# Reordering the end-of-batch work across the tensor, scalar and vector queues: next-batch transposes, the last expert products, the fourth first-pass score block and split second-norm statistics

A Trainium2 kernel in raw Bass, reviewed for correctness before it was run.

## The reference

~~~python
import numpy as np
import jax
import jax.numpy as jnp
def _softmax(x, axis=-1):
    return jax.nn.softmax(x, axis=axis)
def _gelu(x):
    return jax.nn.gelu(x, approximate=True)
def _silu(x):
    return jax.nn.silu(x)
def _sigmoid(x):
    return jax.nn.sigmoid(x)
def _layernorm(x, axis=-1, eps=1e-05):
    m = jnp.mean(x, axis=axis, keepdims=True)
    v = jnp.var(x, axis=axis, keepdims=True)
    return (x - m) / jnp.sqrt(v + eps)
def _scatter_add(tgt, idx, src, axis=0):
    return tgt.at[idx].add(src)
def _segment_sum(src, seg, n):
    return jax.ops.segment_sum(src, seg, n)
kernel_name = 'mk_flamingo_gated_d1_seqx_r4_33381a'
def setup_inputs(seed: int=0):
    np.random.seed(seed)
    _w = jnp.asarray
    def _rec_inputs():
        import jax
        import jax.numpy as jnp
        _rk = jax.random.key(seed)
        x = -0.0002928 + 1 * jax.random.normal(jax.random.fold_in(_rk, 1), (8, 512, 256), jnp.float32)
        _lenS = 512 - jax.random.randint(jax.random.fold_in(_rk, 7), (8,), 0, max(1, 512 // 4) + 1, jnp.int32)
        _lenS2 = 512 - jax.random.randint(jax.random.fold_in(_rk, 8), (8,), 0, max(1, 512 // 4) + 1, jnp.int32)
        _ctx_1024P = jax.random.normal(jax.random.fold_in(_rk, 11), (8, 16, 256), jnp.float32)
        _ctx_1024c = jax.random.dirichlet(jax.random.fold_in(_rk, 511), 0.3 * jnp.ones((16,), jnp.float32), (8, 512))
        _ctx_1024t = jnp.einsum('bsk,bkd->bsd', _ctx_1024c, _ctx_1024P)
        _ctx_1024t = _ctx_1024t * jax.lax.rsqrt(jnp.mean(jnp.square(_ctx_1024t)) + 1e-12) * 0.953939
        ctx_1024 = -1.39393e-06 + 0.999914 * (_ctx_1024t + 0.3 * jax.random.normal(jax.random.fold_in(_rk, 611), (8, 512, 256), jnp.float32))
        _g = jax.random.normal(jax.random.fold_in(_rk, 9001), (2, 1), jnp.float32)
        _g = jnp.sign(_g) * jnp.maximum(jnp.abs(_g), 1.0) + (_g == 0) * 1.0
        g_xattn = _g[0]
        g_ffn = _g[1]
        return (x, ctx_1024, g_xattn, g_ffn)
    x, ctx_1024, g_xattn, g_ffn = _rec_inputs()
    def _L0_xattn_setup():
        import jax, jax.numpy as jnp
        import numpy as np
        D_MODEL = 256
        N_HEADS = 16
        D_K = D_MODEL // N_HEADS
        WINDOW = 64
        B, S = (1, 1024)
        key = jax.random.key(seed)
        ks = jax.random.split(key, 11)
        sc = 1.0 / np.sqrt(D_MODEL)
        inp = {'query': jax.random.normal(ks[0], (B, S, D_MODEL), jnp.float32), 'key': jax.random.normal(ks[1], (B, S, D_MODEL), jnp.float32), 'value': jax.random.normal(ks[2], (B, S, D_MODEL), jnp.float32), 'Wq': jax.random.normal(ks[3], (D_MODEL, D_MODEL), jnp.float32) * sc, 'bq': jax.random.normal(ks[4], (D_MODEL,), jnp.float32) * 0.01, 'Wk': jax.random.normal(ks[5], (D_MODEL, D_MODEL), jnp.float32) * sc, 'bk': jax.random.normal(ks[6], (D_MODEL,), jnp.float32) * 0.01, 'Wv': jax.random.normal(ks[7], (D_MODEL, D_MODEL), jnp.float32) * sc, 'bv': jax.random.normal(ks[8], (D_MODEL,), jnp.float32) * 0.01, 'Wo': jax.random.normal(ks[9], (D_MODEL, D_MODEL), jnp.float32) * sc, 'bo': jax.random.normal(ks[10], (D_MODEL,), jnp.float32) * 0.01}
        return inp
    _L0_xattn_all = _L0_xattn_setup()
    _L0_xattn_in = {k: v for k, v in _L0_xattn_all.items() if k in ('Wq', 'bq', 'Wk', 'bk', 'Wv', 'bv', 'Wo', 'bo')}
    del _L0_xattn_all
    def _L0_ffn_setup():
        import jax, jax.numpy as jnp
        import numpy as np
        TOP_K = 2
        key = jax.random.key(seed)
        k1, k2, k3 = jax.random.split(key, 3)
        B, S, H, E = (4, 512, 256, 8)
        x = jax.random.normal(k1, (B, S, H), dtype=jnp.float32)
        gate_w = jax.random.normal(k2, (E, H), dtype=jnp.float32) / np.sqrt(H)
        gate_b = jnp.zeros((E,), dtype=jnp.float32)
        expert_w = jax.random.normal(k3, (E, H, H), dtype=jnp.float32) / np.sqrt(H)
        expert_b = jnp.zeros((E, H), dtype=jnp.float32)
        return {'x': x, 'gate_w': gate_w, 'gate_b': gate_b, 'expert_w': expert_w, 'expert_b': expert_b}
    _L0_ffn_all = _L0_ffn_setup()
    _L0_ffn_in = {k: v for k, v in _L0_ffn_all.items() if k in ('gate_w', 'gate_b', 'expert_w', 'expert_b')}
    del _L0_ffn_all
    return {'x': x, 'ctx_1024': ctx_1024, 'g_xattn': g_xattn, 'g_ffn': g_ffn, 'L0_xattn_Wq': _L0_xattn_in['Wq'], 'L0_xattn_bq': _L0_xattn_in['bq'], 'L0_xattn_Wk': _L0_xattn_in['Wk'], 'L0_xattn_bk': _L0_xattn_in['bk'], 'L0_xattn_Wv': _L0_xattn_in['Wv'], 'L0_xattn_bv': _L0_xattn_in['bv'], 'L0_xattn_Wo': _L0_xattn_in['Wo'], 'L0_xattn_bo': _L0_xattn_in['bo'], 'L0_ffn_gate_w': _L0_ffn_in['gate_w'], 'L0_ffn_gate_b': _L0_ffn_in['gate_b'], 'L0_ffn_expert_w': _L0_ffn_in['expert_w'], 'L0_ffn_expert_b': _L0_ffn_in['expert_b']}
def reference(x, ctx_1024, g_xattn, g_ffn, L0_xattn_Wq, L0_xattn_bq, L0_xattn_Wk, L0_xattn_bk, L0_xattn_Wv, L0_xattn_bv, L0_xattn_Wo, L0_xattn_bo, L0_ffn_gate_w, L0_ffn_gate_b, L0_ffn_expert_w, L0_ffn_expert_b):
    import jax
    import jax.numpy as jnp
    def _L0_xattn_ref(query, key, value, Wq, bq, Wk, bk, Wv, bv, Wo, bo):
        import jax, jax.numpy as jnp
        import numpy as np
        D_MODEL = 256
        N_HEADS = 16
        D_K = D_MODEL // N_HEADS
        WINDOW = 64
        B, S = (1, 1024)
        b, s, _ = query.shape
        def proj(x, W, bias):
            return (x @ W.T + bias).reshape(b, s, N_HEADS, D_K).transpose(0, 2, 1, 3)
        q = proj(query, Wq, bq)
        k = proj(key, Wk, bk)
        v = proj(value, Wv, bv)
        scores = jnp.einsum('bhqd,bhkd->bhqk', q, k) / np.sqrt(D_K)
        i = jnp.arange(s)[:, None]
        j = jnp.arange(s)[None, :]
        keep = (jnp.abs(i - j) <= WINDOW) & (j <= i)
        scores = jnp.where(keep[None, None], scores, -jnp.inf)
        attn = jax.nn.softmax(scores, axis=-1)
        out = jnp.einsum('bhqk,bhkd->bhqd', attn, v)
        out = out.transpose(0, 2, 1, 3).reshape(b, s, D_MODEL)
        return out @ Wo.T + bo
    def _L0_ffn_ref(x, gate_w, gate_b, expert_w, expert_b):
        import jax, jax.numpy as jnp
        import numpy as np
        TOP_K = 2
        gates = jax.nn.softmax(jnp.einsum('bsh,eh->bse', x, gate_w) + gate_b, axis=-1)
        top_gates, top_idx = jax.lax.top_k(gates, TOP_K)
        expert_out = jnp.einsum('bsh,eoh->bseo', x, expert_w) + expert_b
        selected = jnp.take_along_axis(expert_out, top_idx[..., None], axis=2)
        return (selected * top_gates[..., None]).sum(axis=2)
    x = x + jnp.tanh(g_xattn[0]) * _L0_xattn_ref(_layernorm(x, axis=-1), ctx_1024, ctx_1024, L0_xattn_Wq, L0_xattn_bq, L0_xattn_Wk, L0_xattn_bk, L0_xattn_Wv, L0_xattn_bv, L0_xattn_Wo, L0_xattn_bo)
    x = x + jnp.tanh(g_ffn[0]) * _L0_ffn_ref(_layernorm(x, axis=-1), L0_ffn_gate_w, L0_ffn_gate_b, L0_ffn_expert_w, L0_ffn_expert_b)
    return x
_drawn_inputs = setup_inputs
def setup_inputs(seed=0):
    import zlib
    import numpy as np
    out = dict(_drawn_inputs(seed))
    spreads = {'L0_ffn_gate_b': (0.0, 0.1), 'L0_ffn_expert_b': (0.0, 0.1)}
    factors = {'L0_xattn_bq': 5.884, 'L0_xattn_bk': 64.0, 'L0_xattn_bo': 3.989, 'L0_xattn_bv': 2.77}
    for name, (base, spread) in spreads.items():
        noise = np.random.default_rng([zlib.crc32(name.encode()), seed]).standard_normal(out[name].shape)
        drawn = base * np.exp(spread * noise) if base else spread * noise
        out[name] = jnp.asarray(drawn.astype(out[name].dtype))
    for name, factor in factors.items():
        out[name] = (out[name] * factor).astype(out[name].dtype)
    return out
~~~

## The kernel before

This version passed the check below.

Parts that the change does not touch are left out, as marked.

~~~python
from contextlib import ExitStack
import concourse.bass as bass
from concourse import mybir
F32 = mybir.dt.float32
F16 = mybir.dt.float16
ALU = mybir.AluOpType
ACT = mybir.ActivationFunctionType
AX = mybir.AxisListType
P = 128
BLK = 64
EPS = 1e-5
WS = 64.0
MASKED = -61440.0
ONEHOT = 32768.0
def flamingo_layer(nc, x, ctx_in, g_xattn, g_ffn, Wq, bq, Wk, bk, Wv, bv, Wo, bo,
                   gate_w, gate_b, expert_w, expert_b, out):
    B, S, D = x.shape
    E = gate_w.shape[0]
    H = 16
    DK = D // H
    TP = S // P
    KC = D // P
    HH = H // KC
    NB = S // BLK
    V1 = DK + 1
    NEB = E * D // 512
    QS = WS * DK ** -0.5
    SC = WS * WS
    KW = BLK + S
    assert D == 2 * P and S == 4 * P and DK == 16 and E == 8 and P == 2 * BLK
    with ExitStack() as stack:
        def sb(name, shape, dt=F32):
            return stack.enter_context(nc.sbuf_tensor(name, shape, dt))
        def sem(name):
            return stack.enter_context(nc.semaphore(name))
# ... lines 36 to 105 left out
        ps = stack.enter_context(nc.psum_tensor("ps", [P, 8, 512], F32))
# ... lines 107 to 127 left out
        s_pl = [sem("probs_lo_pool"), sem("probs_lo_vector")]
        s_av, s_a = sem("av_product"), sem("att_done")
        s_at, s_ah, s_al = sem("att_transposed"), sem("attT_hi"), sem("attT_lo")
        s_wo, s_x1 = sem("wo_product"), sem("x1_done")
        s_mv2, s_y2 = sem("stats2"), sem("y2_done")
        s_yt, s_yh, s_yl = sem("y2_transposed"), sem("y2T_hi"), sem("y2T_lo")
# ... lines 134 to 140 left out
        s_add = sem("vector_added")
        c_st1, c_st2, s_rd = sem("vector_stats1"), sem("vector_stats2"), sem("vector_denominators")
        c_gate = sem("vector_gate_chain")
        c_ln1, c_ln2, c_cmp, c_fin = sem("pool_norm1"), sem("pool_norm2"), sem("pool_compare"), sem("pool_final")
        def after(eng, s, value):
            if not (isinstance(value, int) and value <= 0):
                eng.wait_ge(s, value)
        tmp = e_in[:, :, :, :].rearrange("p (u b) q d -> p u b (q d)", u=2)
# ... lines 149 to 161 left out
        WK, WQ, WV, WO = range(4)
        FIRST_BANKS = (4, 5, 6, 7)
        MAX_BANKS = (2, 7)
        LAST_BANKS = (0, 1, 4, 5, 6, 7)
        def expert_bank(j, t, e):
            return LAST_BANKS[(NEB * t + e) % len(LAST_BANKS)] if isinstance(j, int) and j == B - 1 else e % 2
        PASSES = [(0, 0), (0, 1), (1, 0)]
        NPREP = 4 + KC * NEB + 1
        def prep_bank(n):
            return n if n < 4 else 0 if n == 4 else n % 2
        IDENT_MADE, KEYS_MADE, QUERIES_MADE, POOL_CONSTS = 2, 9, 11, 17
        STACKED = 1 + 3 * KC + 3
        block = stack.enter_context(nc.Block())
        @block.sync
        def _(sp):
# ... lines 177 to 200 left out
            def stack_k(i):
                after(sp, s_st, 2 * TP * i)
                if isinstance(i, int) and i == 0:
                    sp.wait_ge(s_zr, 1)
                    sp.wait_ge(s_kop, 5)
# ... lines 206 to 224 left out
            def store(j, t, last=False):
                if t == 2 or last and t == 3:
                    sp.wait_ge(s_add, E * (j + 1) + E * (t - 2))
                else:
                    sp.wait_ge(s_fin, 3 * j + (3, 4, 0, 5)[t])
                sp.dma_start(tok(out, j)[:, t, :], acc[:, t, :]).then_inc(n_out, 16)
            def batch(i, experts, more):
                max_rows(i, 0)
                if more:
                    load_next(i)
                max_rows(i, 1)
                if experts:
                    store(i - 1, 0)
                    store(i - 1, 1)
                if more:
                    stack_k(i + 1)
                    stack_q(i + 1)
                if experts:
                    store(i - 1, 2)
                if more:
                    shift_v(i + 1)
                if experts:
# ... lines 247 to 261 left out
        def _(pe):
# ... lines 263 to 282 left out
            def transpose(bank, src, k, done):
                for t in range(TP):
                    mm = pe.transpose(ps[:, bank, t * P:(t + 1) * P], src[:, t, k * P:(k + 1) * P], ident[:, :])
                mm.then_inc(done, 1)
            def y1_transposes(i, k):
                pe.wait_ge(s_y1, TP * (i + 1))
                transpose(6 + k, y1, k, s_xt)
            def ctx_transposes(i, k):
                pe.wait_ge(n_ctx, 16 * (i + 1))
                transpose(4 + k, c_in, k, s_ct)
# ... lines 293 to 335 left out
            def experts(j, t, e):
                if t == 2 and e >= 2:
                    pe.wait_ge(s_add, E * j + 2 * (e - 1))
                elif t == 3 and e < 2:
                    pe.wait_ge(s_add, E * j + 2 * (e + 3))
                else:
                    pe.wait_ge(s_ma, 3 * NEB * j + NEB * min(t, 2) + e + 1)
                if t == 0 and e == 0:
                    pe.wait_ge(s_ls, j + 1)
                expert_product(t, e, e % 2)
# ... lines 346 to 358 left out
            def expert_product(t, e, bank):
# ... lines 360 to 365 left out
                mm.then_inc(s_mo, 1)
            def first_pass(i, g):
                c, hq = divmod(g, 4)
                bank = FIRST_BANKS[g % 4]
# ... lines 370 to 388 left out
            def second_pass(i, u):
                c, half = divmod(u, 2)
                if u % TP == 0:
                    pe.wait_ge(n_mr[u // TP], 32 * (i + 1))
                if u >= 2:
                    pe.wait_ge(s_pf, 2 * TP * i + u - 1)
                for hh in range(HH):
                    for par in range(2):
                        h, b = HH * half + hh, 2 * c + par
                        col = (2 * hh + par) * BLK
                        mm = pe.matmul(ps[:, 2 + 2 * (u % 2) + col // 512, col % 512:col % 512 + BLK],
                                       window(h, b), q_block(h, b), start=True, stop=True)
                mm.then_inc(s_st, 1)
            def values(i, u):
                c, half = divmod(u, 2)
                pe.wait_ge(s_pl[u % 2], TP * i + u // 2 + 1)
                if u == 0:
                    pe.wait_ge(n_v2, 32 * (i + 1))
                if u == 1:
                    pe.wait_ge(s_ml, 2 * (i + 1))
                if u >= 2:
                    pe.wait_ge(s_a, 2 * TP * i + u - 1)
                for hh in range(HH):
                    for n, (a, b) in enumerate(PASSES):
                        mm = pe.matmul(ps[:, 6 + half, hh * 2 * V1:(hh + 1) * 2 * V1],
                                       pr[:, u % 3, a, hh * P:(hh + 1) * P], vv[:, b, :, c, HH * half + hh, :],
                                       start=n == 0, stop=n == 2)
                mm.then_inc(s_av, 1)
            def output_projection(i):
                pe.wait_ge(s_al, KC * (i + 1))
                by_token(2, attT, WO, s_wo)
            def gate_logits(i, with_experts):
                pe.wait_ge(s_yl, KC * (i + 1))
                if with_experts:
                    pe.wait_ge(s_ma, 3 * NEB * i + 1)
                else:
                    pe.wait_ge(s_wl, NPREP)
                for t in range(TP):
                    n = 0
                    for k in range(KC):
                        for a, w in PASSES:
                            mm = pe.matmul(ps[:, 0, t * E:(t + 1) * E], y2T[:, a, k, t * P:(t + 1) * P],
                                           gwT[:, w, k, :], start=n == 0, stop=n == 5)
                            n += 1
                mm.then_inc(s_lg, 1)
            def batch(i, with_experts, more):
                def expert(t, e):
                    if with_experts:
                        experts(i - 1, t, e)
                if not with_experts:
                    for g in range(4):
                        first_pass(i, g)
                expert(0, 0)
                expert(0, 1)
                for g in range(4, 4 * TP):
                    first_pass(i, g)
                    if not with_experts and g in (12, 14):
                        prep(g // 2 - 1)
                    if g == 4 and with_experts:
                        gates_transposed(i - 1)
                    if g == 6 and with_experts:
                        gate_bias(i - 1)
                    if g == 8:
                        expert(0, 2)
                    if g == 11:
                        max_transposes(i, 0)
                        expert(0, 3)
                    if g == 13:
                        expert(1, 0)
                    if g == 15:
                        expert(1, 1)
                if not with_experts:
                    prep(7)
                    prep(8)
                max_transposes(i, 1)
                second_pass(i, 0)
                expert(1, 2)
                second_pass(i, 1)
                expert(1, 3)
                for u in range(2 * TP):
                    if u + 2 < 2 * TP:
                        second_pass(i, u + 2)
                    if u in (0, 1, 2, 4):
                        expert(2, (0, 1, 2, 4).index(u))
                    if u >= 6:
                        expert(3, u - 6)
                    values(i, u)
                if more:
                    pe.wait_ge(s_a, 2 * TP * (i + 1) - 1)
                    y1_transposes(i + 1, 0)
                    ctx_transposes(i + 1, 0)
                pe.wait_ge(s_a, 2 * TP * (i + 1))
                for k in range(KC):
                    transpose(2 + k, att, k, s_at)
                if more:
                    y1_transposes(i + 1, 1)
                    ctx_transposes(i + 1, 1)
                expert(3, 2)
                output_projection(i)
                if more:
                    project_k(i + 1)
                    project_q(i + 1)
                if not with_experts:
                    for n in range(9, NPREP):
                        prep(n)
                pe.wait_ge(s_y2, TP * (i + 1))
                for k in range(KC):
                    transpose(2 + k, y2, k, s_yt)
                expert(3, 3)
                if more:
                    project_v(i + 1, 0)
                gate_logits(i, with_experts)
                if more:
                    project_v(i + 1, 1)
                    for g in range(4):
                        first_pass(i + 1, g)
            pe.wait_ge(s_pc, IDENT_MADE)
            for k in range(KC):
                ctx_transposes(0, k)
            prep(WK)
            prep(WQ)
            for k in range(KC):
                y1_transposes(0, k)
            pe.wait_ge(s_wl, WK + 1)
            project_k(0)
            pe.wait_ge(s_wl, WQ + 1)
            project_q(0)
            prep(WV)
            prep(WO)
            prep(4)
            pe.wait_ge(s_wl, WV + 1)
            for half in range(2):
                project_v(0, half)
            pe.wait_ge(s_wl, WO + 1)
            pe.wait_ge(s_bl, 1)
            n = 0
            for k in range(KC):
                for a, b in PASSES:
                    mm = pe.matmul(ps[:, 1, 0:D], bv_p[:, a, k, :], wT[:, b, WO, k, :], start=n == 0, stop=n == 5)
                    n += 1
            mm.then_inc(s_bp, 1)
            batch(0, False, True)
            pe.wait_ge(s_pc, POOL_CONSTS)
            pe.wait_ge(n_eb3, 48)
            with pe.Fori(1, B - 1) as i:
                batch(i, True, True)
            batch(B - 1, True, False)
            for n in range(TP * NEB):
                last_experts(n)
                if n == 3:
                    gates_transposed(B - 1)
                if n == 4:
                    gate_bias(B - 1)
        @block.scalar
        def _(act):
            def high(dst, src, ready, count, done, scale=1.0, bias=0.0):
                act.wait_ge(ready, count)
                act.activation(dst, src, ACT.Identity, scale=scale, bias=bias).then_inc(done, 1)
            with nc.allow_non_contiguous_dma(reason="256 biases into their partitions, once"):
                for n, src in ((1, bk), (0, bq)):
                    for j in range(KC):
                        act.dma_start(qkb[:, n, j:j + 1],
                                      src[j * P:(j + 1) * P].rearrange("(h d a) -> d h a", d=DK, a=1)).then_inc(n_c, 16)
                act.dma_start(bv_c[:, :], bv.rearrange("(k p) -> p k", p=P)).then_inc(n_c, 16)
            def prep_high(n):
# ... lines 554 to 558 left out
                else:
                    eb, k = divmod(n - 5, KC)
                    high(eT[:, 0, k, eb * 512:(eb + 1) * 512], ps[:, prep_bank(n), :], s_wt, n + 1, s_wh, scale=WS)
            def y1_high(i):
                for k in range(KC):
                    high(y1T[:, 0, k, :], ps[:, 6 + k, :], s_xt, KC * i + k + 1, s_xh)
# ... lines 565 to 581 left out
            def q_high(i):
                for j in range(KC):
                    high(qs[:, 0, j, :], ps[:, 6 + j, :], s_q, KC * i + j + 1, s_qh, bias=qkbs[:, 0, j:j + 1])
            def v_high(i, q):
                if q == 0:
                    after(act, s_av, 2 * TP * i)
                high(vv[:, 0, 1, 2 * q:2 * q + 2, :, 0:DK], ps[:, 6 + q, :].rearrange("p (t h d) -> p t h d", t=2, h=H),
                     s_v, 2 * i + q + 1, s_vh)
            def copy_gates(j):
                act.wait_ge(s_gT, j + 1)
                act.activation(g3T[:, :], ps[0:3 * E, 2, :].bitcast(F16)[:, 0:S], ACT.Copy).then_inc(s_gc, 1)
            def max_high(i, half):
                cols = slice(half * 2 * P, (half + 1) * 2 * P)
                high(mxT[:, 0, cols], ps[0:H, MAX_BANKS[half], cols], s_mt, 2 * i + half + 1, s_mh, scale=1.0 / SC)
            def exponentials(i, u):
                act.wait_ge(s_st, 2 * TP * i + u + 1)
                if u >= 3:
                    act.wait_ge(s_av, 2 * TP * i + u - 2)
                src = ps[:, 2 + 2 * (u % 2):4 + 2 * (u % 2), :].rearrange("p b c -> p (b c)")
                act.activation(pr[:, u % 3, 0, :], src, ACT.Exp, scale=1.0 / SC).then_inc(s_ph, 1)
                if u >= 2:
                    act.wait_ge(s_pl[u % 2], TP * i + u // 2)
                act.activation(pf[:, u % 2, :], src, ACT.Exp, scale=1.0 / SC).then_inc(s_pf, 1)
            def batch(i, with_experts, more):
                def expert(t, e):
                    if with_experts:
                        experts(i - 1, t, e)
                if with_experts:
                    copy_gates(i - 1)
                for e in range(3):
                    expert(0, e)
                max_high(i, 0)
                expert(0, 3)
                expert(1, 0)
                expert(1, 1)
                if not with_experts:
                    for n in range(5, 9):
                        prep_high(n)
                max_high(i, 1)
                exponentials(i, 0)
                expert(1, 2)
                exponentials(i, 1)
                expert(1, 3)
                for u in range(2, 2 * TP):
                    exponentials(i, u)
                expert(3, 0)
                expert(3, 1)
                for k in range(KC):
                    high(attT[:, 0, k, :], ps[:, 2 + k, :], s_at, KC * i + k + 1, s_ah)
                if more:
                    y1_high(i + 1)
                    ctx_high(i + 1)
                expert(3, 2)
                if more:
                    k_high(i + 1)
                    q_high(i + 1)
                expert(3, 3)
                if not with_experts:
                    for n in range(9, NPREP):
                        prep_high(n)
                for k in range(KC):
                    high(y2T[:, 0, k, :], ps[:, 2 + k, :], s_yt, KC * i + k + 1, s_yh)
                if more:
                    v_high(i + 1, 0)
                act.wait_ge(s_ls, i + 1)
                act.activation(ex[:, :, :], ls[:, :, :], ACT.Exp).then_inc(s_ex, 1)
                if more:
                    v_high(i + 1, 1)
            ctx_high(0)
            prep_high(WK)
            prep_high(WQ)
            act.wait_ge(s_pc, KEYS_MADE)
            key_rows(lambda to, rows: act.activation(to, rows, ACT.Copy), 1, 1, 0)
            y1_high(0)
            act.wait_ge(s_sb, 2)
            k_high(0)
            q_high(0)
            for n in (WV, WO, 4):
                prep_high(n)
            act.wait_ge(s_bw, 1)
            act.activation(bv_p[:, 0, :, :], bv_w[:, :, :], ACT.Identity).then_inc(s_bh, 1)
            for q in range(2):
                v_high(0, q)
            act.wait_ge(n_s, 80)
            act.activation(tg[:, 0:2], g_in[:, :], ACT.Tanh).then_inc(s_tg, 1)
            act.activation(ebp[:, 0, :], eb_in[:, :], ACT.Identity).then_inc(s_ebh, 1)
            batch(0, False, True)
            with act.Fori(1, B - 1) as i:
                batch(i, True, True)
            batch(B - 1, True, False)
            copy_gates(B - 1)
            for t in range(2):
                for e in range(NEB):
                    experts(B - 1, t, e)
        @block.vector
        def _(dve):
            class Chain:
                def __init__(self, s, per):
                    self.s, self.per, self.n = s, per, 0
                def begin(self, i):
                    self.i, self.n = i, 0
                def link(self, ins):
                    ins.then_inc(self.s, 1)
                    self.n += 1
                    dve.wait_ge(self.s, self.i * self.per + self.n)
                def end(self):
                    assert self.n == self.per, (self.n, self.per)
            gate_chain = Chain(c_gate, 9)
            def low(dst, src, hi, ready, count, done, scale=1.0, bias=None):
                dve.wait_ge(ready, count)
                if bias is not None:
                    dve.scalar_tensor_tensor(dst, src, bias, hi, ALU.add, ALU.subtract).then_inc(done, 1)
                elif scale != 1.0:
                    dve.scalar_tensor_tensor(dst, src, scale, hi, ALU.mult, ALU.subtract).then_inc(done, 1)
                else:
                    dve.tensor_tensor(dst, src, hi, ALU.subtract).then_inc(done, 1)
            def prep_low(n):
                if n < 4:
                    low(wT[:, 1, n, :, :].rearrange("p k o -> p (k o)"), ps[:, prep_bank(n), :],
                        wT[:, 0, n, :, :].rearrange("p k o -> p (k o)"), s_wh, n + 1, s_wl, scale=QS if n == WQ else WS)
                elif n == 4:
                    low(gwT[:, 1, :, :].rearrange("p k o -> p (k o)"), ps[:, 0, 0:KC * E],
                        gwT[:, 0, :, :].rearrange("p k o -> p (k o)"), s_wh, n + 1, s_wl, scale=WS)
                else:
                    eb, k = divmod(n - 5, KC)
                    low(eT[:, 1, k, eb * 512:(eb + 1) * 512], ps[:, prep_bank(n), :],
                        eT[:, 0, k, eb * 512:(eb + 1) * 512], s_wh, n + 1, s_wl, scale=WS)
            def norm_statistics(i):
                dve.wait_ge(n_x, 16 * (i + 1))
                for t in range(TP):
                    a = dve.bn_stats(st1[:, t, :], x_in[:, t, :])
                a.then_inc(c_st1, 1)
                dve.wait_ge(s_pc, 1)
                dve.wait_ge(c_st1, i + 1)
                for t in range(TP):
                    a = dve.bn_aggr(mv1[:, t, :], st1[:, t, :])
                a.then_inc(s_mv1, 1)
            def normalise(src, mv, rs, dst, done):
                for t in range(TP):
                    dve.tensor_scalar(dst[:, t, :], src[:, t, :], mv[:, t, 0:1], rs[:, t:t + 1],
                                      ALU.subtract, ALU.mult).then_inc(done, 1)
            def first_norm(i):
                after(dve, s_xt, KC * i)
                dve.wait_ge(s_rs1, i + 1)
                normalise(x_in, mv1, rs1, y1, s_y1)
            def second_norm(i):
                after(dve, s_yt, KC * i)
                dve.wait_ge(s_rs2, i + 1)
                normalise(res, mv2, rs2, y2, s_y2)
            def second_statistics(i):
                dve.wait_ge(s_x1, 2 * (i + 1))
                for t in range(TP):
                    a = dve.bn_stats(st2[:, t, :], res[:, t, :])
                a.then_inc(c_st2, 1)
                dve.wait_ge(s_pc, 1)
                dve.wait_ge(c_st2, i + 1)
                for t in range(TP):
                    a = dve.bn_aggr(mv2[:, t, :], st2[:, t, :])
                a.then_inc(s_mv2, 1)
            def y1_low(i):
                for k in range(KC):
                    low(y1T[:, 1, k, :], ps[:, 6 + k, :], y1T[:, 0, k, :], s_xh, KC * i + k + 1, s_xl)
            def ctx_low(i):
                for k in range(KC):
                    low(cT[:, 1, k, :], ps[:, 4 + k, :], cT[:, 0, k, :], s_ch, KC * i + k + 1, s_cl)
            def maximum(i, g):
                c, hq = divmod(g, 4)
                dve.wait_ge(s_sc, 4 * TP * i + g + 1)
                dve.tensor_reduce(mx[:, c, 4 * hq:4 * hq + 4], ps[:, FIRST_BANKS[g % 4], :].rearrange("p (h k) -> p h k", h=4),
                                  AX.X, ALU.max).then_inc(s_mx, 1)
            def gates(i, more):
                gate_chain.begin(i)
                link = gate_chain.link
                dve.wait_ge(s_lg, i + 1)
                link(dve.scalar_tensor_tensor(lg[:, :, :], ps[:, 0, 0:TP * E].rearrange("p (t e) -> p t e", e=E), 1.0 / WS,
                                              gb_b[:, :].unsqueeze(1).to_broadcast([P, TP, E]), ALU.mult, ALU.add))
                link(dve.tensor_reduce(lmx[:, :], lg[:, :, :], AX.X, ALU.max))
                dve.tensor_tensor(ls[:, :, :], lg[:, :, :], lmx[:, :].unsqueeze(2).to_broadcast([P, TP, E]),
                                  ALU.subtract).then_inc(s_ls, 1)
                dve.wait_ge(s_ex, i + 1)
                mine = ex[:, :, :].unsqueeze(3).to_broadcast([P, TP, E, E])
                other = ex[:, :, :].unsqueeze(2).to_broadcast([P, TP, E, E])
                dve.tensor_tensor(gtw[:, :, :, :], other, mine, ALU.is_gt)
                dve.tensor_tensor(geq[:, :, :, :], other, mine, ALU.is_equal).then_inc(s_geq, 1)
                link(dve.tensor_reduce(esum[:, :], ex[:, :, :], AX.X, ALU.add))
                link(dve.reciprocal(erec[:, :], esum[:, :]))
                dve.tensor_scalar(erec[:, :], erec[:, :], tg[:, 1:2], None, ALU.mult).then_inc(c_gate, 1)
                gate_chain.n += 1
                if more:
                    v_low(i + 1, 1)
                    maximum(i + 1, 0)
                dve.wait_ge(s_cmp, i + 1)
                link(dve.tensor_reduce(rank[:, :, :], gtw[:, :, :, :], AX.X, ALU.add))
                link(dve.scalar_tensor_tensor(gsel[:, :, :], rank[:, :, :], 1.5, ex[:, :, :], ALU.is_lt, ALU.mult))
                link(dve.tensor_tensor(gt[:, :, :], gsel[:, :, :], erec[:, :].unsqueeze(2).to_broadcast([P, TP, E]),
                                       ALU.mult))
                dve.tensor_scalar(gs[:, :, :], gt[:, :, :], 1.0 / WS, None, ALU.mult)
                dve.tensor_copy(g3[:, :, 0:E], gt[:, :, :])
                link(dve.tensor_copy(g3[:, :, E:2 * E], gt[:, :, :]))
                dve.tensor_tensor(g3[:, :, 2 * E:3 * E], gt[:, :, :], g3[:, :, 0:E], ALU.subtract).then_inc(s_g, 1)
                gate_chain.end()
            def start_acc(j):
                dve.wait_ge(n_out, 16 * TP * j + 16)
                for q in range(2):
# ... lines 786 to 799 left out
            def normalise_att(i, u):
                c, half = divmod(u, 2)
                o = ps[:, 6 + half, 0:HH * 2 * V1].rearrange("p (h r v) -> p h r v", h=HH, r=2)
                dve.wait_ge(s_av, 2 * TP * i + u + 1)
                dve.reciprocal(rden[:, half, :], o[:, :, 1, DK]).then_inc(s_rd, 1)
                dve.wait_ge(s_rd, 2 * TP * i + u + 1)
                for r in range(2):
                    rows = slice(r * BLK, (r + 1) * BLK)
                    a = dve.tensor_tensor(
                        att[rows, c, half * P:(half + 1) * P].rearrange("p (h d) -> p h d", h=HH),
                        o[rows, :, r, 0:DK],
                        rden[rows, half, :].unsqueeze(2).to_broadcast([BLK, HH, DK]), ALU.mult)
                a.then_inc(s_a, 1)
            def max_low(i, half):
                cols = slice(half * 2 * P, (half + 1) * 2 * P)
                low(mxT[:, 1, cols], ps[0:H, MAX_BANKS[half], cols], mxT[:, 0, cols], s_mh, 2 * i + half + 1, s_ml,
                    scale=1.0 / SC)
            def probs_low(i, u):
                if u >= 3:
                    dve.wait_ge(s_av, 2 * TP * i + u - 2)
                low(pr[:, u % 3, 1, :], pf[:, 1, :], pr[:, u % 3, 0, :], s_pf, 2 * TP * i + u + 1, s_pl[1])
            def experts(j, t, e):
                first = E * j + E * (t - 2) + 2 * e
                dve.wait_ge(s_mo, TP * NEB * j + NEB * t + e + 1)
                for q in range(2):
                    if e + q:
                        dve.wait_ge(s_add, first + q)
                    else:
                        dve.wait_ge(s_ac, 2 * j + 2)
                    dve.scalar_tensor_tensor(acc[:, t, :], ps[:, expert_bank(j, t, e), q * D:(q + 1) * D],
                                             gs[:, t, 2 * e + q:2 * e + q + 1], acc[:, t, :],
                                             ALU.mult, ALU.add).then_inc(s_add, 1)
            def batch(i, with_experts, more):
                for g in range(1 if with_experts else 0, 4 * TP):
                    maximum(i, g)
                    if with_experts and g == 7:
                        start_acc(i - 1)
                    if g == 11:
                        max_low(i, 0)
                    if not with_experts and g > 12:
                        prep_low(g - 8)
                if not with_experts:
                    prep_low(8)
                max_low(i, 1)
                for u in range(2 * TP):
                    if u % 2:
                        probs_low(i, u)
                    if u >= 1:
                        normalise_att(i, u - 1)
                    if more and u == 0:
                        norm_statistics(i + 1)
                    if more and u == 2:
                        first_norm(i + 1)
                    if with_experts and u in (1, 2, 4, 5):
                        experts(i - 1, 2, (1, 2, 4, 5).index(u))
                normalise_att(i, 2 * TP - 1)
                for k in range(KC):
                    low(attT[:, 1, k, :], ps[:, 2 + k, :], attT[:, 0, k, :], s_ah, KC * i + k + 1, s_al)
                if more:
                    y1_low(i + 1)
                    ctx_low(i + 1)
                dve.wait_ge(s_res, i + 1)
                for q in range(2):
                    dve.wait_ge(s_wo, 2 * i + q + 1)
                    r = res[:, 2 * q:2 * q + 2, :].rearrange("p t d -> p (t d)")
                    dve.scalar_tensor_tensor(r, ps[:, 2 + q, :], tg[:, 2:3], r, ALU.mult, ALU.add).then_inc(s_x1, 1)
                second_statistics(i)
                if more:
                    k_low(i + 1)
                second_norm(i)
                if more:
                    q_low(i + 1)
                if not with_experts:
                    for n in range(9, NPREP):
                        prep_low(n)
                for k in range(KC):
                    low(y2T[:, 1, k, :], ps[:, 2 + k, :], y2T[:, 0, k, :], s_yh, KC * i + k + 1, s_yl)
                if more:
                    v_low(i + 1, 0)
                gates(i, more)
            dve.memset(zrow[:, :], 0.0).then_inc(s_zr, 1)
            dve.memset(vv[:, 0, 1, :, :, DK:V1], WS)
            dve.memset(vv[:, 1, 1, :, :, DK:V1], 0.0)
            dve.memset(bv_w[:, :, :], 0.0).then_inc(s_bz, 1)
            dve.memset(vv[0:BLK, :, 0, 0, :, :], 0.0)
            dve.memset(acc[:, 0, 0:1], 0.0).then_inc(n_out, 16)
            dve.wait_ge(s_pc, KEYS_MADE)
            key_rows(dve.tensor_copy, 0, 0, 2)
            key_rows(dve.tensor_copy, 0, 1, 1)
            key_rows(dve.tensor_copy, 1, 0, 1)
            norm_statistics(0)
            ctx_low(0)
            first_norm(0)
            prep_low(WK)
            dve.wait_ge(n_c, 80)
            dve.tensor_scalar(qkbs[:, 1, :], qkb[:, 1, :], WS, None, ALU.mult).then_inc(s_sb, 1)
            dve.tensor_scalar(qkbs[:, 0, :], qkb[:, 0, :], QS, None, ALU.mult).then_inc(s_sb, 1)
            prep_low(WQ)
            dve.tensor_copy(k_op[:, :].rearrange("p (h c) -> p h c", h=H)[:, :, 0:BLK],
                            tmpl_k[:, 2, :].unsqueeze(1).to_broadcast([P, H, BLK])).then_inc(s_kop, 1)
            dve.wait_ge(s_pc, QUERIES_MADE)
            dve.tensor_copy(q_op[:, :, :].rearrange("p h (b q) -> p (h b) q", q=BLK),
                            tmpl_q[:, :].unsqueeze(1).to_broadcast([P, H * NB, BLK])).then_inc(s_qop, 1)
            y1_low(0)
            dve.wait_ge(s_sb, 2)
            k_low(0)
            q_low(0)
            dve.wait_ge(s_bz, 1)
            dve.tensor_tensor(bv_w[:, :, :], bv_w[:, :, :], bv_c[:, :].unsqueeze(2).to_broadcast([P, KC, P]),
                              ALU.add).then_inc(s_bw, 1)
            for n in (WV, WO, 4):
                prep_low(n)
            dve.wait_ge(s_bh, 1)
            dve.tensor_tensor(bv_p[:, 1, :, :], bv_w[:, :, :], bv_p[:, 0, :, :], ALU.subtract).then_inc(s_bl, 1)
            for q in range(2):
                v_low(0, q)
            dve.wait_ge(s_tg, 1)
# ... lines 917 to 933 left out
        def _(pool):
# ... lines 935 to 973 left out
            def deviation(i, mv, n, rs, chain, done):
                pool.tensor_tensor(ve[:, n, :], mv[:, :, 1], epst[:, :], ALU.add).then_inc(chain, 1)
                pool.wait_ge(chain, i + 1)
                pool.tensor_tensor(rs[:, :], ve[:, n, :], mhalf[:, :], ALU.pow).then_inc(done, 1)
            def first_norm(i):
                pool.wait_ge(s_mv1, i + 1)
                deviation(i, mv1, 0, rs1, c_ln1, s_rs1)
# ... lines 981 to 1010 left out
            def compare(i):
# ... lines 1012 to 1017 left out
                pool.tensor_tensor(gtw[:, :, :, :], gtw[:, :, :, :], geq[:, :, :, :], ALU.add).then_inc(s_cmp, 1)
            def batch(i, with_experts, more):
                residual(i)
                if with_experts:
                    experts(i - 1, 0, range(3))
                for u in range(0, 2 * TP, 2):
                    probs_low(i, u)
                    if u == 0:
                        if with_experts:
                            experts(i - 1, 0, range(3, 5))
                        if more:
                            first_norm(i + 1)
                    elif with_experts:
                        experts(i - 1, 1, ([0], [1, 2], [3, 4])[u // 2 - 1])
# ... lines 1032 to 1035 left out
                compare(i)
            first_norm(0)
            pool.wait_ge(s_bo, 2)
            batch(0, False, True)
# ... lines 1040 to 1044 left out
_INS = ['x', 'ctx_1024', 'g_xattn', 'g_ffn', 'L0_xattn_Wq', 'L0_xattn_bq', 'L0_xattn_Wk', 'L0_xattn_bk',
        'L0_xattn_Wv', 'L0_xattn_bv', 'L0_xattn_Wo', 'L0_xattn_bo', 'L0_ffn_gate_w', 'L0_ffn_gate_b',
        'L0_ffn_expert_w', 'L0_ffn_expert_b']
def kernel(**inputs):
# ... lines 1049 to 1054 left out
    for name in _INS:
        a = _np.ascontiguousarray(inputs[name])
        arrays[f"in_{name}"] = a
        args.append(nc.dram_tensor(f"in_{name}", a.shape, _mybir.dt.from_np(a.dtype), kind="ExternalInput").ap())
    args.append(nc.dram_tensor("out_0", inputs["x"].shape, _mybir.dt.float32, kind="ExternalOutput").ap())
# ... lines 1060 to 1062 left out
~~~

## The change

The change shortens the serial tail between attention and the gate logits of each batch. The context transposes of the next batch start as soon as the last `values` product is issued. The next batch's first layer norm, and the `y1` transposes behind it, move after the attention normalisation. Expert product (3,3) moves ahead of the `y2` transposes on the tensor queue, while its evacuation moves behind `y2_high` on the scalar queue. The second-norm statistics are taken per half, and one first-pass score block slides past the next batch's first expert product so that its bank has longer to drain.

~~~diff
--- before.py
+++ after.py
@@ -435,11 +435,12 @@
                 def expert(t, e):
                     if with_experts:
                         experts(i - 1, t, e)
                 if not with_experts:
-                    for g in range(4):
+                    for g in range(3):
                         first_pass(i, g)
                 expert(0, 0)
+                first_pass(i, 3)
                 expert(0, 1)
                 for g in range(4, 4 * TP):
                     first_pass(i, g)
                     if not with_experts and g in (12, 14):
@@ -473,35 +474,34 @@
                     if u >= 6:
                         expert(3, u - 6)
                     values(i, u)
                 if more:
-                    pe.wait_ge(s_a, 2 * TP * (i + 1) - 1)
-                    y1_transposes(i + 1, 0)
-                    ctx_transposes(i + 1, 0)
+                    for k in range(KC):
+                        ctx_transposes(i + 1, k)
                 pe.wait_ge(s_a, 2 * TP * (i + 1))
                 for k in range(KC):
                     transpose(2 + k, att, k, s_at)
-                if more:
-                    y1_transposes(i + 1, 1)
-                    ctx_transposes(i + 1, 1)
                 expert(3, 2)
+                if more:
+                    for k in range(KC):
+                        y1_transposes(i + 1, k)
                 output_projection(i)
                 if more:
                     project_k(i + 1)
                     project_q(i + 1)
+                expert(3, 3)
                 if not with_experts:
                     for n in range(9, NPREP):
                         prep(n)
                 pe.wait_ge(s_y2, TP * (i + 1))
                 for k in range(KC):
                     transpose(2 + k, y2, k, s_yt)
-                expert(3, 3)
                 if more:
                     project_v(i + 1, 0)
                 gate_logits(i, with_experts)
                 if more:
                     project_v(i + 1, 1)
-                    for g in range(4):
+                    for g in range(3):
                         first_pass(i + 1, g)
             pe.wait_ge(s_pc, IDENT_MADE)
             for k in range(KC):
                 ctx_transposes(0, k)
@@ -628,20 +628,20 @@
                 expert(3, 1)
                 for k in range(KC):
                     high(attT[:, 0, k, :], ps[:, 2 + k, :], s_at, KC * i + k + 1, s_ah)
                 if more:
-                    y1_high(i + 1)
                     ctx_high(i + 1)
                 expert(3, 2)
                 if more:
+                    y1_high(i + 1)
                     k_high(i + 1)
                     q_high(i + 1)
-                expert(3, 3)
                 if not with_experts:
                     for n in range(9, NPREP):
                         prep_high(n)
                 for k in range(KC):
                     high(y2T[:, 0, k, :], ps[:, 2 + k, :], s_yt, KC * i + k + 1, s_yh)
+                expert(3, 3)
                 if more:
                     v_high(i + 1, 0)
                 act.wait_ge(s_ls, i + 1)
                 act.activation(ex[:, :, :], ls[:, :, :], ACT.Exp).then_inc(s_ex, 1)
@@ -727,13 +727,15 @@
             def second_norm(i):
                 after(dve, s_yt, KC * i)
                 dve.wait_ge(s_rs2, i + 1)
                 normalise(res, mv2, rs2, y2, s_y2)
-            def second_statistics(i):
-                dve.wait_ge(s_x1, 2 * (i + 1))
-                for t in range(TP):
+            def second_statistics(i, q):
+                dve.wait_ge(s_x1, 2 * i + q + 1)
+                for t in range(2 * q, 2 * q + 2):
                     a = dve.bn_stats(st2[:, t, :], res[:, t, :])
-                a.then_inc(c_st2, 1)
+                if q == 1:
+                    a.then_inc(c_st2, 1)
+            def second_aggregate(i):
                 dve.wait_ge(s_pc, 1)
                 dve.wait_ge(c_st2, i + 1)
                 for t in range(TP):
                     a = dve.bn_aggr(mv2[:, t, :], st2[:, t, :])
@@ -847,24 +849,25 @@
                     if u >= 1:
                         normalise_att(i, u - 1)
                     if more and u == 0:
                         norm_statistics(i + 1)
-                    if more and u == 2:
-                        first_norm(i + 1)
                     if with_experts and u in (1, 2, 4, 5):
                         experts(i - 1, 2, (1, 2, 4, 5).index(u))
                 normalise_att(i, 2 * TP - 1)
+                if more:
+                    first_norm(i + 1)
                 for k in range(KC):
                     low(attT[:, 1, k, :], ps[:, 2 + k, :], attT[:, 0, k, :], s_ah, KC * i + k + 1, s_al)
                 if more:
+                    ctx_low(i + 1)
                     y1_low(i + 1)
-                    ctx_low(i + 1)
                 dve.wait_ge(s_res, i + 1)
                 for q in range(2):
                     dve.wait_ge(s_wo, 2 * i + q + 1)
                     r = res[:, 2 * q:2 * q + 2, :].rearrange("p t d -> p (t d)")
                     dve.scalar_tensor_tensor(r, ps[:, 2 + q, :], tg[:, 2:3], r, ALU.mult, ALU.add).then_inc(s_x1, 1)
-                second_statistics(i)
+                    second_statistics(i, q)
+                second_aggregate(i)
                 if more:
                     k_low(i + 1)
                 second_norm(i)
                 if more:
~~~

## The check

The check is the build for the chip, then a run in the instruction-level simulator with its race detector on. The run must end, and the outputs must be finite and agree with the reference within bounds. The ways it can end:

A. it passes
B. a data race: two accesses to the same memory (SBUF, PSUM or DRAM) that nothing orders, a PSUM bank conflict among them
C. a semaphore race: a wait that different increments can meet, or an increment or clear that is not ordered with a wait and can change what the wait sees
D. deadlock or hang: instructions wait on each other for ever, whether the build finds the cycle, the simulator stops, or the run times out
E. NaN or inf turns up in an output or on the way
F. wrong values: finite, but they differ from the reference by more than the check allows
G. a read of memory that was never written or still holds another tile's data, or an access out of bounds
H. the build refuses the kernel: no space, an operand or instruction that the hardware rules do not allow, or a check of the builder such as low-precision accumulation
I. the chip stops the program with an error

## The review, before the run

**Banks 4 and 5, context transposes.** They lose `pe.wait_ge(s_a, 2 * TP * (i + 1) - 1)`. The last readers are the two Exp reads of `exponentials(i, 7)`. `values(i, 7)` waits `s_pl[1] >= 4i+4`. That is the vector `probs_low(i, 7)`, which waits `s_pf >= 8i+8`, the second Exp read. The transposes follow on the same queue, so the banks are free. The `n_ctx` wait is kept, and `cT` is rewritten only after `s_ct`, which follows the old projections on PE.

**Banks 6 and 7, `y1` transposes.** They now follow `pe.wait_ge(s_a, 2 * TP * (i + 1))`, so both halves have been read by `normalise_att`. This is stricter than before for bank 6.

**Banks 2 and 3.** The order is attention transposes, `s_al`, output projection, `s_y2`, `y2` transposes. It is unchanged.

**`y2T` overwrite.** Expert (3,3) reads the previous batch's `y2T`. The old guard was that ACT evacuated (3,3) before `y2_high`. Now PE issues (3,3) before the `y2` transposes, so `s_yt` implies those matmuls are done. The two moves match.

**`gs` overwrite.** ACT still runs `experts(i-1, 3, 3)` before `act.activation(ex...)`. DVE waits `s_ex` before it rewrites `gs`.

**Bank 1.** ACT reads it for (3,3) later than before. PE's (3,3) waits `s_ma >= 12j+12`. The formula carries an offset of two, so this is the evacuation of (3,1). The next (0,1) waits `12(j+1)+2`, the evacuation of (3,3). `gate_logits` waits `12i+1`, which is (3,2) on bank 0. The order of increments on `s_ma` and `s_mo` is unchanged.

**First-pass block 3.** Batch 0 issues g = 0, 1, 2, then 3. Every later batch gets 0 to 2 from the preceding tail and 3 at its head, including `B - 1`. Each g is issued once and in order, so `s_sc` counts hold. Expert (0,0) needs `s_ls`, which DVE posts before `v_low(i+1, 1)` and `maximum(i+1, 0)`. No cycle arises, and moving a bank writer later on its queue loses no ordering ahead of it.

**Deadlock.**
- `first_norm(i+1)` on DVE needs `s_rs1 >= i+2`. Pool posts it after `norm_statistics(i+1)` at u = 0.
- `y1_low` now also sits behind ACT (3,2). That needs PE (3,2), which needs ACT (3,0), issued before the attention highs.
- ACT (3,3) now sits behind `y2_high`, which needs Pool's second deviation. The old PE already waited `s_y2` before issuing (3,3). Since that version ran, Pool must produce `s_rs2` before it waits for (3,3).
- Context before `y1` matches the start-up order (`ctx_low(0)` before `y1_low(0)`), so the projections' own waits already cover it.

**`x_in`, `mv1`, `rs1`.** They are read later by `first_norm(i+1)`. The next statistics follow on DVE after waits that depend on `y1`. The next load follows `max_rows(i+1, 0)`, which depends on scores made from that `y1`.

**Split statistics.** `s_x1` reaches 2i+1 and then 2i+2 from DVE alone. Each half waits for its own residual update, and the halves of `res` are disjoint. `c_st2` still rises once per batch, on the last `bn_stats`. In-order completion covers the three before it, as in the old code.

**Numerics, shapes, uninitialised reads.** No operand, dtype or bank extent changes, and every read still follows its producer.

**Least trusted place.** `last_experts` is not shown. In the old order `s_yl` implied that ACT had finished reading bank 1 for (3,3); now it does not. If the n = 1 product on bank 1 had no `s_ma` wait of its own, it would race. `gate_logits` and `experts` both state such waits even where they were already implied, so an explicit wait is likely there too.

A 91%, B 4%, C 1%, D 2%, E 0.3%, F 0.7%, G 0.4%, H 0.4%, I 0.2%.

Forecast: A.

## The result

The version passed the check.

## Which parts matter

Each of these was run through the same check:

- the change without its part at lines 439 to 479 (from `for g in range(4):`) of the kernel before: deadlocked ("DeadlockException: Deadlock detected! / simulate(): machine quiescent with 50 timeline(s) still parked — deadlock: /   core 0 I-106: parked on SemWait { wait: SyncWait { sync_type: semaphore, id: 145, ant_name: Some("k_hi"), wait_mode: sem_ge_imm, wait_value: Some(3), wait_reg: None }, receive_overhead_ns: 0 }")
- the change without its part at lines 483 to 491 (from `if more:`) of the kernel before: failed with a data race ("PsumBankConflict: PSUM bank conflict (core 0): Activation READ(ps) and the earlier PE WRITE(ps) both use PSUM bank 5, partitions 0-31, and nothing orders them: the earlier instruction is PE instruction #580 and engine Activation is only synchronized with PE instructions through #572. Two engines may not access one 2048-byte PSUM bank within the same 32-partition quadrant at the same time, reads included and whether or not their bytes overlap (here partitions 0-127 on PE and 0-127 on Activation): the bank is one single-ported RAM per partition and the har")

## Why

The change passed, so each moved access still has an order. The code and the two reduced runs show where that order comes from.

**Banks 4 and 5.** The early `pe.wait_ge(s_a, 2 * TP * (i + 1) - 1)` is gone, and the context transposes now follow `values(i, 7)` directly. That product waits `s_pl[1] >= 4i+4`. DVE posts this from `probs_low(i, 7)`, which itself waits `s_pf >= 8i+8`, the second Exp read of banks 4 and 5. Every reader has therefore finished. If `values` waited only for the first Exp read, the second could meet the transposes. Not run.

**One context transpose per bank per batch.** The run without lines 483 to 491 breaks this. Its PE queue issues both context transposes early and then `ctx_transposes(i + 1, 1)` again after the attention transposes. `s_ct` already covers the first write of bank 5, so ACT may read while the second is in flight. The message names that pair: an Activation read and a PE write on bank 5. From #572 to #580 there is room for four `y1` transposes and four context transposes after the last attention transpose. This fits, though the numbering is inferred.

**One increment per half.** The run without lines 439 to 479 has the opposite defect. On PE, only `ctx_transposes(i + 1, 0)` remains, so after the prologue's two increments `s_ct` stops at 3 in batch 0. In ACT's order, `ctx_high(1)` precedes `k_high(1)`. By the pattern of `y1_high`, its second half needs `s_ct >= 4`. `k_high(1)` is then never reached, and `k_hi` never becomes 3, the value in the message. The body of `ctx_high` is not printed, and the message does not name the waiting engine.

**Banks 6 and 7.** The `y1` transposes now follow `pe.wait_ge(s_a, 2 * TP * (i + 1))`, so both halves have been read by `normalise_att`.

**Expert (3,3).** PE issues it before the `y2` transposes, and ACT drains it after `y2_high`. The product reads the old `y2T`. `y2_high` waits `s_yt`, which PE posts later on the same queue, so the overwrite comes last. Moving only the ACT side would let `y2_high` overwrite `y2T` before or during the product. Not run. `gs` stays intact because ACT drains (3,3) before the gate Exp, and DVE waits `s_ex` before rewriting it.

**Fourth score block.** Each batch issues g = 0 to 3 once. Batch 0 does so at its head. Later batches take 0 to 2 from the preceding tail and 3 after `expert(0, 0)`. The wait of that expert on `s_ls` is met before DVE asks for `maximum(i, 0)`, so no cycle forms.

**Split statistics.** Each half waits `s_x1 >= 2i+q+1`, and `c_st2` rises once, on q = 1. Keeping the old `2 * (i + 1)` in the first half would make DVE wait for an increment that stands later on its own queue. Not run.

**What stays open.** Both reduced runs mix several edits, so neither isolates the dropped `s_a` wait or the fourth block. The ACT and DVE hunks were not removed alone. The waits inside `last_experts` and the offset in `s_ma` lie in lines left out. The pass covers them only as a whole.

## On a chip

The Trainium skill's VectorE page warns of a known trn2 bug in which high-rate semaphore increments from one engine can deadlock another, and this code attaches an increment to very many ACT and DVE instructions. Nothing shown says whether the simulator models that, and no run shows any gain in time.

## The review in hindsight

The forecast was right. The deciding step was the chain for banks 4 and 5: "`values(i, 7)` waits `s_pl[1] >= 4i+4`", followed through `probs_low` to the second Exp read. It replaced the deleted wait with a line of code rather than with trust. Treating the two moves of (3,3) as a pair was equally sound.

One step was stated more firmly than the print allows. "The formula carries an offset of two" is consistent with every wait shown, and some offset is needed for batch 0's expert products to start at all, but the increments that create it are not printed.

The doubt about `last_experts` was marked as a guess, and the pass shows that no race was reported there, though not which wait prevents it. The review checked that the transposes moved safely. It did not state a count that both reduced runs broke: two context transposes, and two increments of `s_ct`, per batch.

## What to carry to other kernels

When transposes or products move along a queue, count each bank write and each increment per trip after the move. In the two reduced runs, one missing context transpose went with a deadlock, and one repeated context transpose went with a PSUM bank conflict. When a wait is deleted, look for a wait that still stands ahead of the moved access and follow its chain to the last access of the bank by another engine, by bank and not by address, since the Trainium skill's PSUM page says any two engines that use one bank and quadrant at the same time collide. Edits that split one move over several hunks must be judged together.
